# A change to a kernel

A Trainium2 kernel in raw Bass for eight cores. Each change is traced through the code before it is run; then its result is given, and at the end why.

## The inputs

From the reference program:

~~~python
kernel_name = 'mk_dlrm_tower_d1_rec_r8_fe93c4'
~~~

The reference program's inputs, by name, type and shape, before any split over the cores:

~~~text
dense_ctx: float32 [2048, 16]
ids: int32 [2048, 27]
tbl_0: float32 [1000, 128]
tbl_1: float32 [1250, 128]
tbl_2: float32 [1000, 128]
tbl_3: float32 [1000, 128]
tbl_4: float32 [12500, 128]
tbl_5: float32 [1250, 128]
tbl_6: float32 [1000, 128]
tbl_7: float32 [1000, 128]
tbl_8: float32 [12500, 128]
tbl_9: float32 [125000, 128]
tbl_10: float32 [12500, 128]
tbl_11: float32 [1000, 128]
tbl_12: float32 [1000, 128]
tbl_13: float32 [12500, 128]
tbl_14: float32 [12500, 128]
tbl_15: float32 [12500, 128]
tbl_16: float32 [1250, 128]
tbl_17: float32 [12500, 128]
tbl_18: float32 [1000, 128]
tbl_19: float32 [12500, 128]
tbl_20: float32 [1000, 128]
tbl_21: float32 [1000, 128]
tbl_22: float32 [1000, 128]
tbl_23: float32 [1000, 128]
tbl_24: float32 [12500, 128]
tbl_25: float32 [1000, 128]
tbl_26: float32 [1000, 128]
W_top1: float32 [367, 512]
b_top1: float32 [512]
W_top2: float32 [512, 256]
b_top2: float32 [256]
W_top3: float32 [256, 1]
~~~

## The kernel

This version passes the check below. Lines that stand in the diff are not repeated here, as marked.

~~~python
from contextlib import ExitStack
import numpy as np
import concourse.bass as bass
from concourse import mybir
F32 = mybir.dt.float32
F32R = mybir.dt.float32r
I32 = mybir.dt.int32
ALU = mybir.AluOpType
ACT = mybir.ActivationFunctionType
P = 128
CORES = 8
BATCH = 2048
B = BATCH // CORES
HALVES = B // P
F = 27
D = 128
CTX = 16
H1, H2 = 512, 256
PAIRS = F * (F - 1) // 2
ROWS = 1000
CHUNKS = -(-ROWS // P)
ONE_HOT = (2, 3, 11, 12, 20, 21, 22, 23, 25, 26)
UNIT = 2
HOT_UNITS = len(ONE_HOT) // UNIT
RAW_SLOTS = 4
SPLIT_SLOTS = 4
HOT_SLOTS = 3
ACT_CHUNKS = (0, 2, 2, 1, 2)
GATHERED = tuple(f for f in range(F) if f not in ONE_HOT)
SIZES = (4, 4, 4, 4, 1)
assert sum(SIZES) == len(GATHERED)
ROW_ORDER = [(h, k) for h in range(HALVES) for k in range(len(SIZES))]
# ... lines 33 to 86 stand in the diff
    ctx = ExitStack()
    with ctx:
        def sb(name, shape, dt=F32):
            return ctx.enter_context(nc.sbuf_tensor(name, shape, dt))
        def psum(name, shape):
            return ctx.enter_context(nc.psum_tensor(name, shape, F32))
        def sem(name):
            return ctx.enter_context(nc.semaphore(name))
# ... lines 95 to 101 stand in the diff
        tab_hi = sb("tab_hi", [P, SPLIT_SLOTS, CHUNKS * D], F32R)
        tab_lo = sb("tab_lo", [P, SPLIT_SLOTS, CHUNKS * D], F32R)
        one_hot = sb("one_hot", [P, HOT_SLOTS, CHUNKS, UNIT * B], F32R)
# ... lines 105 to 131 stand in the diff
        gathered = [[sem(f"gathered{h}_{k}") for k in range(len(SIZES))] for h in range(HALVES)]
        stored = sem("stored")
        ident_zero = sem("ident_zero")
        ident_done = sem("ident_done")
        row_done = sem("row_done")
        ones_done = sem("ones_done")
        x_pads_done = sem("x_pads_done")
        z_pads_done = sem("z_pads_done")
        oh_ready = sem("oh_ready")
        oh_act_ready = sem("oh_act_ready")
        distance_done = sem("distance_done")
        minus_row_done = sem("minus_row_done")
# ... lines 144 to 210 stand in the diff
                load_table(i)
                if i + 1 < HOT_UNITS:
                    load_hot_ids(i + 1)
            sp.wait_ge(z_pads_done, 1)
            for q in range(4):
                sp.dma_start(z[32 * q + CTX_ROW:32 * q + CTX_ROW + CTX // 4, 0, :],
# ... lines 217 to 232 stand in the diff
            pool.wait_ge(ident_zero, 1)
            pool.affine_select(out=ident[:, :], in_=ident[:, :], compare_op=ALU.not_equal, fill=1.0,
                               base=0, pattern=[[-1, P]], channel_multiplier=1).then_inc(ident_done, 1)
            pool.iota(row_of[:, :], pattern=[[1, CHUNKS]], base=0, channel_multiplier=CHUNKS,
                      allow_small_or_imprecise_dtypes=True).then_inc(row_done, 1)
            pool.memset(x[:, :, F:FS], 0.0).then_inc(x_pads_done, 1)
            pool.wait_ge(ids_loaded, 16)
            for h, k in ROW_ORDER:
                for f in ROW_UNITS[k]:
                    pool.indirect_dma_start(
                        out=rows[:, h, GATHERED.index(f), :], out_offset=None, in_=tables[f][:, :],
                        in_offset=bass.IndirectOffsetOnAxis(ap=ids_sb[:, h, f:f + 1], axis=0),
# ... lines 245 to 254 stand in the diff
                    dve.wait_ge(hot_done, UNIT * (u - HOT_SLOTS + 1))
# ... lines 256 to 302 stand in the diff
            act.activation(minus_row[:, :], row_of[:, :], ACT.Copy, scale=-1.0).then_inc(minus_row_done, 1)
            def compare(u):
                act.wait_ge(minus_row_done, 1)
                act.wait_ge(hot_ids_loaded[u], 16)
                if u >= HOT_SLOTS:
                    act.wait_ge(hot_done, UNIT * (u - HOT_SLOTS + 1))
                chunks = range(CHUNKS - ACT_CHUNKS[u], CHUNKS)
                for c in chunks:
                    act.activation(one_hot[:, u % HOT_SLOTS, c, :], hot_ids_sb[:, u, :], ACT.Abs,
                                   bias=minus_row[:, c:c + 1]).then_inc(distance_done, 1)
                for n, c in enumerate(chunks):
# ... lines 314 to 335 stand in the diff
                         banks[:, X_BANKS[at % len(X_BANKS)], 0:len(unit) * ns].rearrange("p (f b) -> p b f", b=ns)
                         ).then_inc(x_out, 1)
            def copy_hot(u):
                act.wait_ge(hot_done, UNIT * (u + 1))
                copy_x(ONE_HOT[UNIT * u:UNIT * u + UNIT], 0, B, FILLS.index(("hot", u)))
            def copy_rows(h, k):
# ... lines 342 to 361 stand in the diff
                at = FILLS.index(fill)
                if at >= len(X_BANKS):
                    pe.wait_ge(x_out, at - len(X_BANKS) + 1)
                return banks[:, X_BANKS[at % len(X_BANKS)], :]
            def hot_unit(u):
                dst = bank_free(("hot", u))
                whole = u < WHOLE_UNITS
                for i in range(UNIT):
                    table = UNIT * u + i
                    slot = (table - WHOLE) % SPLIT_SLOTS
                    if whole:
                        pe.wait_ge(raw_loaded[table], 16)
                        parts = [raw[:, table, :]]
                    else:
                        pe.wait_ge(tab_lo_done, table - WHOLE + 1)
                        parts = [tab_hi[:, slot, :], tab_lo[:, slot, :]]
                    for c in range(CHUNKS):
                        if i == 0:
                            own = CHUNKS - ACT_CHUNKS[u]
                            if c < own:
                                pe.wait_ge(oh_ready, CHUNKS * u - sum(ACT_CHUNKS[:u]) + c + 1)
                            else:
                                pe.wait_ge(oh_act_ready, sum(ACT_CHUNKS[:u]) + c - own + 1)
                        hot = one_hot[:, u % HOT_SLOTS, c, i * B:(i + 1) * B]
                        if whole:
                            hot = hot.bitcast(F32)
                        for n, part in enumerate(parts):
                            last = pe.matmul(dst[:, i * B:(i + 1) * B], part[:, c * D:(c + 1) * D], hot,
                                             start=(c == n == 0), stop=(c == CHUNKS - 1 and n == len(parts) - 1))
                    last.then_inc(hot_done, 1)
            def row_unit(h, k):
                dst = bank_free(("row", h, k))
                pe.wait_ge(gathered[h][k], 16 * len(ROW_UNITS[k]))
# ... lines 395 to 483 stand in the diff
    return at.reshape(P, J)
def kernel(**inputs):
    import concourse.bacc as bacc
    from concourse.bass_utils import run_bass_kernel_spmd as run
    nc = bacc.Bacc("TRN2", target_bir_lowering=False, num_devices=CORES)
    arrays = [{} for _ in range(CORES)]
    def given(name, of_core):
        for core in range(CORES):
            arrays[core]["in_" + name] = of_core[core]
        a = of_core[0]
        return nc.dram_tensor("in_" + name, a.shape, mybir.dt.from_np(a.dtype), kind="ExternalInput").ap()
    def repeated(name, a):
        return given(name, [np.ascontiguousarray(a)] * CORES)
    def split(name, a, axis, shape):
        return given(name, [np.ascontiguousarray(part).reshape(shape) for part in np.split(a, CORES, axis)])
    ids = np.asarray(inputs["ids"])
    w1 = np.asarray(inputs["W_top1"])
    b1 = np.asarray(inputs["b_top1"])
    joined = np.concatenate([w1, np.zeros((1, H1), w1.dtype), b1[None]])
    hot = [np.asarray(inputs[f"tbl_{f}"]) for f in ONE_HOT]
    pad = np.zeros((P * CHUNKS - ROWS, D), hot[0].dtype)
    hot_tables = np.stack([np.concatenate([t, pad]).reshape(P, CHUNKS * D) for t in hot])
    args = [split("ids", ids, 0, (B, F)),
            split("hot_ids", ids.T[list(ONE_HOT)], 1, (HOT_UNITS, UNIT * B)),
            split("ctx_t", np.asarray(inputs["dense_ctx"]).T, 1, (CTX, B)),
            {f: repeated(f"tbl_{f}", inputs[f"tbl_{f}"]) for f in GATHERED},
            repeated("hot_tables", hot_tables), repeated("w1z", joined[w1_rows()]),
            repeated("W_top2", inputs["W_top2"]), repeated("b_top2", inputs["b_top2"]),
            repeated("W_top3", inputs["W_top3"])]
    out = nc.dram_tensor("out_0", (B, 1), F32, kind="ExternalOutput").ap()
    build(nc, *args, out)
    r = run(nc, arrays, core_ids=list(range(CORES)))
    return np.concatenate([r.results[core]["out_0"] for core in range(CORES)])
~~~

## The check

Each version is built for the chip and then run in the instruction-level simulator with its race detector on. The run must end, and the outputs must be finite and agree with the reference within bounds. A version can fail by a data race, a semaphore race, a deadlock, NaN or inf, wrong values, a read of memory that it has not written, or a refusal by the build. The simulator fills memory that was never written with NaN and refuses most reads of bytes that still belong to an earlier tile.

## Change 1, to the kernel above

~~~diff
--- before.py
+++ after.py
@@ -33,54 +33,30 @@
 ROW_UNITS = [GATHERED[sum(SIZES[:k]):sum(SIZES[:k + 1])] for k in range(len(SIZES))]
 COLUMNS = ONE_HOT + GATHERED
 FS = 32
-J = 4
-PAINT = [[(0, F, 1), (1, F, 2), (2, F, 6), (3, F, 0)],
-         [(0, 20, 4), (1, 24, 5), (2, 12, 2), (3, 16, 3)],
-         [(0, 4, 0), (1, 8, 1)]]
+J = 7
+MOVING = 4 * J
 CTX_ROW = F
 BIAS_SLOT = (3, FS - 1, 0)
 GROUPS_BANK = 4
 BANKS = 8
-BATCH_BANKS = [(range(5, 8), range(0, 2), range(5, 8)), (range(0, 2), range(2, 5), range(5, 8))]
-X_BANKS = (2, 3, 4)
-L1_BANK = (0, 5)
-TURN_BANKS = ((1, 2), (6, 7))
-L2_BANK = (3, 4)
-BATCHES = [(h, b) for h in range(HALVES) for b in range(len(BATCH_BANKS[h]))]
-assert all(4 * GROUPS_BANK * sum(map(len, banks)) == P for banks in BATCH_BANKS)
-ACT_SAMPLES = [(0, 1), (0, 1)]
-DVE_SAMPLES = [(2, 3), (2, 3)]
-Z_PARTS = (slice(0, 1), slice(1, J))
-TURNS = len(TURN_BANKS[0])
+BATCH_BANKS = (range(2, 5), range(5, 8), range(2, 4))
+X_BANKS = (0, 1)
+L1_BANKS = (5, 6)
+TURN_BANKS = (7, 3)
+L2_BANK = 4
+Y_BANK = 0
+assert 4 * GROUPS_BANK * sum(map(len, BATCH_BANKS)) == P
+COPIES = 8
+ACT_SAMPLES = (0, 1)
+DVE_SAMPLES = (2, 3)
+TURNS = len(TURN_BANKS)
 TURN = H1 // TURNS
 WHOLE_UNITS = 1
 WHOLE = WHOLE_UNITS * UNIT
 assert WHOLE <= RAW_SLOTS
-W1_PART = CHUNKS * D // H1
-W1_PARTS = J // W1_PART
-W1_RAW = len(ONE_HOT)
-W2_RAW = W1_RAW + W1_PARTS
-assert H1 // P * H2 == CHUNKS * D
-PE_ORDER = [("hot", 0), ("hot", 1), ("row", 0, 0), ("hot", 2), ("row", 0, 1), ("row", 0, 2), ("hot", 3),
-    ("row", 0, 3), ("hot", 4), ("row", 0, 4), ("row", 1, 0), ("row", 1, 1), ("gram", 0, 0),
-    ("gram", 0, 1), ("row", 1, 2), ("gram", 0, 2), ("row", 1, 3), ("row", 1, 4),
-    ("gram", 1, 0), ("gram", 1, 1), ("gram", 1, 2), ("l1", 0), ("l1lo", 0),
-    ("bias", 0), ("bias", 1), ("l1", 1), ("turn", 0, 0), ("turn", 0, 1), ("l1lo", 1), ("l2", 0, 0),
-    ("turn", 1, 0), ("turn", 1, 1), ("l2", 0, 1), ("l2lo", 0), ("l2", 1, 0), ("l2", 1, 1), ("l2lo", 1)]
-ACT_ORDER = [("compare", 1), ("compare", 2), ("hi", 2), ("hi", 3), ("hot", 0), ("compare", 3),
-    ("hi", 4), ("hi", 5), ("hot", 1), ("hi", 6), ("row", 0, 0), ("hi", 7), ("hot", 2), ("row", 0, 1), ("hi", 8),
-    ("row", 0, 2), ("hi", 9), ("compare", 4), ("hot", 3), ("row", 0, 3), ("w1hi", 0),
-    ("w1hi", 1), ("hot", 4), ("row", 0, 4), ("row", 1, 0), ("w2hi",), ("b2hi",), ("row", 1, 1), ("z", 0, 0),
-    ("z", 0, 1), ("row", 1, 2), ("row", 1, 3), ("row", 1, 4), ("z", 0, 2),
-    ("z", 1, 0), ("z", 1, 1), ("z", 1, 2), ("relu", 0, 0), ("relu", 0, 1), ("h1hi", 0, 0), ("h1hi", 0, 1),
-    ("relu", 1, 0), ("relu", 1, 1), ("h1hi", 1, 0), ("h1hi", 1, 1)]
-DVE_ORDER = [("compare", 0, range(8)), ("compare", 1, range(6)), ("compare", 2, range(6)), ("lo", 2), ("lo", 3),
-    ("compare", 3, range(5)), ("lo", 4), ("compare", 3, range(5, 7)), ("lo", 5), ("lo", 6), ("lo", 7),
-    ("compare", 4, range(6)), ("lo", 8), ("lo", 9), ("w1lo", 0), ("w1lo", 1),
-    ("w2lo",), ("b2lo",), ("z", 0, 0), ("z", 0, 1), ("z", 0, 2), ("zsplit", 0), ("z", 1, 0), ("z", 1, 1),
-    ("z", 1, 2), ("zsplit", 1), ("h1lo", 0, 0), ("h1lo", 0, 1), ("h1lo", 1, 0), ("h1lo", 1, 1),
-    ("l3", 0), ("l3", 1)]
-FILLS = [s for s in PE_ORDER if s[0] in ("hot", "row")]
+FILLS = (("hot", 0), ("hot", 1), ("row", 0, 0), ("hot", 2), ("row", 0, 1), ("row", 0, 2), ("hot", 3),
+         ("row", 0, 3), ("hot", 4), ("row", 0, 4), ("row", 1, 0), ("row", 1, 1), ("row", 1, 2), ("row", 1, 3),
+         ("row", 1, 4))
 def fills_of(h):
     return 1 + max(i for i, s in enumerate(FILLS) if s[0] == "hot" or s[1] <= h)
 def build(nc, ids, hot_ids, ctx_t, tables, hot_tables, w1z, w2, b2, w3, out):
@@ -95,7 +71,7 @@
         ident = sb("ident", [P, P])
         row_of = sb("row_of", [P, CHUNKS])
         minus_row = sb("minus_row", [P, CHUNKS])
-        ones = sb("ones", [1, P], F32R)
+        ones = sb("ones", [1, P])
         ids_sb = sb("ids_sb", [P, HALVES, F], I32)
         hot_ids_sb = sb("hot_ids_sb", [P, HOT_UNITS, UNIT * B], I32)
         raw = sb("raw", [P, RAW_SLOTS, CHUNKS * D])
@@ -105,27 +81,25 @@
         rows = sb("rows", [P, HALVES, len(GATHERED), D])
         x = sb("x", [P, B, FS])
         z = sb("z", [P, J, B])
-        z_hi = sb("z_hi", [P, J, B], F32R)
-        z_lo = sb("z_lo", [P, J, B], F32R)
-        w1_hi = sb("w1_hi", [P, J, H1], F32R)
-        w1_lo = sb("w1_lo", [P, J, H1], F32R)
-        w2_hi = sb("w2_hi", [P, H1 // P, H2], F32R)
-        w2_lo = sb("w2_lo", [P, H1 // P, H2], F32R)
-        b2_hi = sb("b2_hi", [1, H2], F32R)
-        b2_lo = sb("b2_lo", [1, H2], F32R)
+        w1 = sb("w1", [P, J, H1])
+        w2_sb = sb("w2_sb", [P, H1 // P, H2])
+        b2_sb = sb("b2_sb", [1, H2])
         w3_sb = sb("w3_sb", [P, H2])
         h1 = sb("h1", [P, HALVES, H1])
-        b2_sb = h1[0:1, HALVES - 1, 0:H2]
-        h1_hi = sb("h1_hi", [P, HALVES, H1 // P, P], F32R)
-        h1_lo = sb("h1_lo", [P, HALVES, H1 // P, P], F32R)
+        h1_t = sb("h1_t", [P, HALVES, H1 // P, P])
+        h2 = sb("h2", [P, H2])
         y = sb("y", [P, HALVES])
+        y_t = sb("y_t", [HALVES, P])
         banks = psum("banks", [P, BANKS, 512])
-        l1_ps = [banks[:, bank, 0:H1] for bank in L1_BANK]
-        l2_ps = [banks[:, bank, 0:H2] for bank in L2_BANK]
-        turn_ps = [[banks[:, bank, 0:TURN] for bank in turns] for turns in TURN_BANKS]
+        l1_ps = [banks[:, bank, 0:TURN] for bank in L1_BANKS]
+        l2_ps = banks[:, L2_BANK, 0:H2]
+        turn_ps = [banks[:, bank, 0:TURN] for bank in TURN_BANKS]
+        y_ps = banks[0:HALVES, Y_BANK, 0:P]
         ids_loaded = sem("ids_loaded")
         hot_ids_loaded = [sem(f"hot_ids_loaded{u}") for u in range(HOT_UNITS)]
         raw_loaded = [sem(f"raw_loaded{i}") for i in range(RAW_SLOTS)]
+        w1_loaded = sem("w1_loaded")
+        w2_loaded = sem("w2_loaded")
         b2_loaded = sem("b2_loaded")
         w3_loaded = sem("w3_loaded")
         ctx_loaded = sem("ctx_loaded")
@@ -144,67 +118,51 @@
         hot_done = sem("hot_done")
         tab_hi_done = sem("tab_hi_done")
         tab_lo_done = sem("tab_lo_done")
-        w1_hi_done = sem("w1_hi_done")
-        w1_lo_done = sem("w1_lo_done")
-        w2_hi_done = sem("w2_hi_done")
-        w2_lo_done = sem("w2_lo_done")
-        b2_hi_done = sem("b2_hi_done")
-        b2_lo_done = sem("b2_lo_done")
         transposed = sem("transposed")
         x_out = sem("x_out")
         gram_ready = sem("gram_ready")
-        z_act = [sem(f"z_act{h}") for h in range(HALVES)]
-        z_dve = [sem(f"z_dve{h}") for h in range(HALVES)]
-        z_hi_done = sem("z_hi_done")
-        z_lo_done = sem("z_lo_done")
+        z_act = sem("z_act")
+        z_dve = sem("z_dve")
         l1_ready = sem("l1_ready")
-        relu_done = sem("relu_done")
+        relu_done = [sem(f"relu_done{t}") for t in range(TURNS)]
         turned = sem("turned")
-        h1_hi_done = sem("h1_hi_done")
-        h1_lo_done = sem("h1_lo_done")
+        h1_t_done = [sem(f"h1_t_done{t}") for t in range(TURNS)]
         l2_ready = sem("l2_ready")
         y_done = sem("y_done")
+        y_turned = sem("y_turned")
+        y_t_done = sem("y_t_done")
         def half(h):
             return slice(h * P, (h + 1) * P)
-        def raw_weights(i, columns):
-            return raw[:, i % RAW_SLOTS, :].rearrange("p (a n) -> p a n", n=columns)
         def first_sample(h, b):
-            return h * P + 4 * GROUPS_BANK * sum(map(len, BATCH_BANKS[h][:b]))
+            return h * P + 4 * GROUPS_BANK * sum(map(len, BATCH_BANKS[:b]))
         def copy_pairs(engine, copy, h, b, samples, signal):
-            at, own = BATCHES.index((h, b)), BATCH_BANKS[h][b]
+            own = BATCH_BANKS[b]
             s0, ns = first_sample(h, b), 4 * GROUPS_BANK * len(own)
-            src = banks[:, own[0]:own[-1] + 1, 0:GROUPS_BANK * 4 * F].rearrange("p a (g s m) -> p a g s m",
-                                                                              g=GROUPS_BANK, s=4)
+            src = banks[:, own[0]:own[-1] + 1, 0:GROUPS_BANK * 4 * MOVING].rearrange(
+                "p a (g s m) -> p a g s m", g=GROUPS_BANK, s=4)
             dst = z[:, :, s0:s0 + ns].rearrange("p j (a g s) -> p a g s j", g=GROUPS_BANK, s=4)
-            engine.wait_ge(gram_ready, at + 1)
-            steps = len(PAINT) * len(samples)
-            for layer, rects in enumerate(PAINT):
-                for n, s in enumerate(samples):
-                    if layer:
-                        engine.wait_ge(signal[h], steps * b + (layer - 1) * len(samples) + n + 1)
-                    for q, nr, group in rects:
-                        c, nj = group * J, min(J, F - group * J)
-                        last = copy(dst[32 * q:32 * q + nr, :, :, s, 0:nj], src[32 * s:32 * s + nr, :, :, s, c:c + nj])
-                    last.then_inc(signal[h], 1)
+            engine.wait_ge(gram_ready, len(BATCH_BANKS) * h + b + 1)
+            for s in samples:
+                for q in range(4):
+                    last = copy(dst[32 * q:32 * q + F, :, :, s, :],
+                                src[32 * s:32 * s + F, :, :, s, q * J:(q + 1) * J])
+            last.then_inc(signal, 1)
         def wait_copied(engine, h, b):
-            engine.wait_ge(z_act[h], len(PAINT) * len(ACT_SAMPLES[h]) * (b + 1))
-            engine.wait_ge(z_dve[h], len(PAINT) * len(DVE_SAMPLES[h]) * (b + 1))
+            engine.wait_ge(z_act, len(BATCH_BANKS) * h + b + 1)
+            engine.wait_ge(z_dve, len(BATCH_BANKS) * h + b + 1)
         block = ctx.enter_context(nc.Block())
         @block.sync
         def _(sp):
             def load_hot_ids(u):
                 sp.dma_start(hot_ids_sb[:, u, :],
                              hot_ids[u:u + 1, :].to_broadcast([P, UNIT * B])).then_inc(hot_ids_loaded[u], 16)
-            def load_raw(i, values):
+            def load_table(i):
                 before = i - RAW_SLOTS
                 if 0 <= before < WHOLE:
                     sp.wait_ge(hot_done, before + 1)
                 elif before >= 0:
                     sp.wait_ge(tab_lo_done, before - WHOLE + 1)
-                sp.dma_start(raw[:, i % RAW_SLOTS, :].rearrange("p (a n) -> p a n", n=values.shape[-1]),
-                             values).then_inc(raw_loaded[i % RAW_SLOTS], 16)
-            def load_table(i):
-                load_raw(i, hot_tables[i, :, :].unsqueeze(1))
+                sp.dma_start(raw[:, i % RAW_SLOTS, :], hot_tables[i, :, :]).then_inc(raw_loaded[i % RAW_SLOTS], 16)
             sp.dma_start(ids_sb[:, :, :], ids.rearrange("(h p) f -> p h f", p=P)).then_inc(ids_loaded, 16)
             load_hot_ids(0)
             for i in range(RAW_SLOTS):
@@ -217,16 +175,13 @@
                              ctx_t[q * CTX // 4:(q + 1) * CTX // 4, :]).then_inc(ctx_loaded, 16)
             for i in range(RAW_SLOTS, len(ONE_HOT)):
                 load_table(i)
-            for n in range(W1_PARTS):
-                load_raw(W1_RAW + n, w1z[:, n * W1_PART:(n + 1) * W1_PART, :])
-            load_raw(W2_RAW, w2.rearrange("(k p) n -> p k n", p=P))
-            sp.dma_start(b2_sb, b2.unsqueeze(0)).then_inc(b2_loaded, 16)
+            sp.dma_start(w1[:, :, :], w1z).then_inc(w1_loaded, 16)
+            sp.dma_start(b2_sb[:, :], b2.unsqueeze(0)).then_inc(b2_loaded, 16)
+            sp.dma_start(w2_sb[:, :, :], w2.rearrange("(k p) n -> p k n", p=P)).then_inc(w2_loaded, 16)
             sp.dma_start(w3_sb[:, :], w3.rearrange("k o -> o k").to_broadcast([P, H2])).then_inc(w3_loaded, 16)
-            for h in range(HALVES):
-                sp.wait_ge(y_done, h + 1)
-                with nc.allow_non_contiguous_dma(reason="one result a partition"):
-                    sp.dma_start(out[half(h), :], y[:, h:h + 1]).then_inc(stored, 16)
-            sp.wait_ge(stored, 16 * HALVES)
+            sp.wait_ge(y_t_done, 1)
+            sp.dma_start(out.rearrange("(h p) o -> h (p o)", p=P), y_t[:, :]).then_inc(stored, 16)
+            sp.wait_ge(stored, 16)
         @block.gpsimd
         def _(pool):
             pool.memset(ident[:, :], 0.0).then_inc(ident_zero, 1)
@@ -245,10 +200,6 @@
                     ).then_inc(gathered[h][k], 16)
         @block.vector
         def _(dve):
-            dve.memset(z[:, :, :], 1.0).then_inc(z_pads_done, 1)
-            dve.wait_ge(z_pads_done, 1)
-            dve.tensor_copy(ones[:, :], z[0:1, 0, 0:P]).then_inc(ones_done, 1)
-            dve.wait_ge(row_done, 1)
             def compare(u, chunks):
                 dve.wait_ge(hot_ids_loaded[u], 16)
                 if u >= HOT_SLOTS:
@@ -256,47 +207,59 @@
                 for c in chunks:
                     dve.tensor_scalar(one_hot[:, u % HOT_SLOTS, c, :], hot_ids_sb[:, u, :],
                                       row_of[:, c:c + 1], None, ALU.is_equal).then_inc(oh_ready, 1)
-            def low_part(lo, whole, hi):
-                return dve.tensor_tensor(lo, whole, hi.bitcast(F32), ALU.subtract)
             def split_table(i):
                 dve.wait_ge(tab_hi_done, i - WHOLE + 1)
                 slot = (i - WHOLE) % SPLIT_SLOTS
-                low_part(tab_lo[:, slot, :], raw[:, i % RAW_SLOTS, :], tab_hi[:, slot, :]).then_inc(tab_lo_done, 1)
-            def split_w1(n):
-                dve.wait_ge(w1_hi_done, n + 1)
-                part = slice(n * W1_PART, (n + 1) * W1_PART)
-                low_part(w1_lo[:, part, :], raw_weights(W1_RAW + n, H1), w1_hi[:, part, :]).then_inc(w1_lo_done, 1)
-            def split_w2():
-                dve.wait_ge(w2_hi_done, 1)
-                low_part(w2_lo[:, :, :], raw_weights(W2_RAW, H2), w2_hi[:, :, :]).then_inc(w2_lo_done, 1)
-            def split_b2():
-                dve.wait_ge(b2_hi_done, 1)
-                low_part(b2_lo[:, :], b2_sb, b2_hi[:, :]).then_inc(b2_lo_done, 1)
+                dve.tensor_tensor(tab_lo[:, slot, :], raw[:, i % RAW_SLOTS, :], tab_hi[:, slot, :].bitcast(F32),
+                                  ALU.subtract).then_inc(tab_lo_done, 1)
             def copy_z(h, b):
-                copy_pairs(dve, dve.tensor_copy, h, b, DVE_SAMPLES[h], z_dve)
-            def split_z(h):
-                wait_copied(dve, h, len(BATCH_BANKS[h]) - 1)
-                dve.wait_ge(ctx_loaded, 16 * 4)
-                for part in Z_PARTS:
-                    dve.tensor_copy(z_hi[:, part, half(h)], z[:, part, half(h)]).then_inc(z_hi_done, 1)
-                dve.wait_ge(z_hi_done, len(Z_PARTS) * (h + 1))
-                dve.tensor_tensor(z_lo[:, :, half(h)], z[:, :, half(h)], z_hi[:, :, half(h)].bitcast(F32),
-                                  ALU.subtract).then_inc(z_lo_done, 1)
-            def split_h1(h, t):
-                dve.wait_ge(h1_hi_done, TURNS * h + t + 1)
-                k = slice(t * TURN // P, (t + 1) * TURN // P)
-                dve.tensor_tensor(h1_lo[:, h, k, :], turn_ps[h][t].rearrange("p (k b) -> p k b", b=P),
-                                  h1_hi[:, h, k, :].bitcast(F32), ALU.subtract).then_inc(h1_lo_done, 1)
+                copy_pairs(dve, dve.tensor_copy, h, b, DVE_SAMPLES, z_dve)
+            def relu_h1(h):
+                dve.wait_ge(l1_ready, TURNS * h + 2)
+                dve.tensor_scalar_max(h1[:, h, TURN:H1], l1_ps[1], 0.0).then_inc(relu_done[1], 1)
+            def copy_h1_t(h):
+                dve.wait_ge(turned, TURNS * h + 2)
+                dve.tensor_copy(h1_t[:, h, TURN // P:H1 // P, :],
+                                turn_ps[1].rearrange("p (k b) -> p k b", b=P)).then_inc(h1_t_done[1], 1)
             def layer3(h):
-                if h == 0:
-                    dve.wait_ge(w3_loaded, 16)
+                dve.wait_ge(w3_loaded, 16)
+                if h:
+                    dve.wait_ge(y_done, h)
                 dve.wait_ge(l2_ready, h + 1)
-                dve.scalar_tensor_tensor(h1[:, h, 0:H2], l2_ps[h], 0.0, w3_sb[:, :], ALU.max, ALU.mult,
+                dve.scalar_tensor_tensor(h2[:, :], l2_ps, 0.0, w3_sb[:, :], ALU.max, ALU.mult,
                                          accum_out=y[:, h:h + 1]).then_inc(y_done, 1)
-            steps = {"compare": compare, "lo": split_table, "w1lo": split_w1, "w2lo": split_w2, "b2lo": split_b2, "z": copy_z,
-                     "zsplit": split_z, "h1lo": split_h1, "l3": layer3}
-            for kind, *at in DVE_ORDER:
-                steps[kind](*at)
+            dve.memset(ones[:, :], 1.0).then_inc(ones_done, 1)
+            dve.memset(z[:, :, :], 1.0).then_inc(z_pads_done, 1)
+            dve.wait_ge(row_done, 1)
+            compare(0, range(8))
+            compare(1, range(6))
+            compare(2, range(6))
+            split_table(2)
+            split_table(3)
+            compare(3, range(5))
+            split_table(4)
+            compare(3, range(5, 7))
+            split_table(5)
+            split_table(6)
+            split_table(7)
+            compare(4, range(6))
+            split_table(8)
+            split_table(9)
+            dve.wait_ge(z_pads_done, 1)
+            copy_z(0, 0)
+            copy_z(0, 1)
+            copy_z(0, 2)
+            relu_h1(0)
+            copy_h1_t(0)
+            layer3(0)
+            copy_z(1, 0)
+            copy_z(1, 1)
+            copy_z(1, 2)
+            relu_h1(1)
+            copy_h1_t(1)
+            layer3(1)
+            dve.wait_ge(y_turned, 1)
+            dve.tensor_copy(y_t[:, :], y_ps).then_inc(y_t_done, 1)
         @block.scalar
         def _(act):
             act.wait_ge(row_done, 1)
@@ -314,22 +277,11 @@
                     act.wait_ge(distance_done, sum(ACT_CHUNKS[:u]) + n + 1)
                     at = one_hot[:, u % HOT_SLOTS, c, :]
                     act.activation(at, at.bitcast(F32), ACT.Relu, bias=1.0, scale=-1.0).then_inc(oh_act_ready, 1)
-            def wait_raw(i):
+            def split_table(i):
                 act.wait_ge(raw_loaded[i % RAW_SLOTS], 16 * (i // RAW_SLOTS + 1))
-            def split_table(i):
-                wait_raw(i)
                 if i - WHOLE >= SPLIT_SLOTS:
                     act.wait_ge(hot_done, i - SPLIT_SLOTS + 1)
                 act.copy(tab_hi[:, (i - WHOLE) % SPLIT_SLOTS, :], raw[:, i % RAW_SLOTS, :]).then_inc(tab_hi_done, 1)
-            def split_w1(n):
-                wait_raw(W1_RAW + n)
-                act.copy(w1_hi[:, n * W1_PART:(n + 1) * W1_PART, :], raw_weights(W1_RAW + n, H1)).then_inc(w1_hi_done, 1)
-            def split_w2():
-                wait_raw(W2_RAW)
-                act.copy(w2_hi[:, :, :], raw_weights(W2_RAW, H2)).then_inc(w2_hi_done, 1)
-            def split_b2():
-                act.wait_ge(b2_loaded, 16)
-                act.copy(b2_hi[:, :], b2_sb).then_inc(b2_hi_done, 1)
             def copy_x(unit, s0, ns, at):
                 c = COLUMNS.index(unit[0])
                 act.copy(x[:, s0:s0 + ns, c:c + len(unit)],
@@ -342,20 +294,52 @@
                 act.wait_ge(transposed, ROW_ORDER.index((h, k)) + 1)
                 copy_x(ROW_UNITS[k], h * P, P, FILLS.index(("row", h, k)))
             def copy_z(h, b):
-                copy_pairs(act, act.copy, h, b, ACT_SAMPLES[h], z_act)
-            def relu_h1(h, t):
-                act.wait_ge(l1_ready, h + 1)
-                part = slice(t * TURN, (t + 1) * TURN)
-                act.activation(h1[:, h, part], l1_ps[h][:, part], ACT.Relu).then_inc(relu_done, 1)
-            def split_h1(h, t):
-                act.wait_ge(turned, TURNS * h + t + 1)
-                k = slice(t * TURN // P, (t + 1) * TURN // P)
-                act.copy(h1_hi[:, h, k, :],
-                         turn_ps[h][t].rearrange("p (k b) -> p k b", b=P)).then_inc(h1_hi_done, 1)
-            steps = {"compare": compare, "hi": split_table, "w1hi": split_w1, "w2hi": split_w2, "b2hi": split_b2, "hot": copy_hot, "row": copy_rows,
-                     "z": copy_z, "relu": relu_h1, "h1hi": split_h1}
-            for kind, *at in ACT_ORDER:
-                steps[kind](*at)
+                copy_pairs(act, act.copy, h, b, ACT_SAMPLES, z_act)
+            def relu_h1(h):
+                act.wait_ge(l1_ready, TURNS * h + 1)
+                act.activation(h1[:, h, 0:TURN], l1_ps[0], ACT.Relu).then_inc(relu_done[0], 1)
+            def copy_h1_t(h):
+                act.wait_ge(turned, TURNS * h + 1)
+                act.copy(h1_t[:, h, 0:TURN // P, :],
+                         turn_ps[0].rearrange("p (k b) -> p k b", b=P)).then_inc(h1_t_done[0], 1)
+            compare(1)
+            compare(2)
+            split_table(2)
+            split_table(3)
+            copy_hot(0)
+            compare(3)
+            split_table(4)
+            split_table(5)
+            copy_hot(1)
+            split_table(6)
+            copy_rows(0, 0)
+            split_table(7)
+            copy_hot(2)
+            copy_rows(0, 1)
+            split_table(8)
+            copy_rows(0, 2)
+            split_table(9)
+            compare(4)
+            copy_hot(3)
+            copy_rows(0, 3)
+            copy_hot(4)
+            copy_rows(0, 4)
+            copy_rows(1, 0)
+            copy_rows(1, 1)
+            act.wait_ge(z_pads_done, 1)
+            copy_z(0, 0)
+            copy_z(0, 1)
+            copy_rows(1, 2)
+            copy_z(0, 2)
+            copy_rows(1, 3)
+            relu_h1(0)
+            copy_h1_t(0)
+            copy_rows(1, 4)
+            copy_z(1, 0)
+            copy_z(1, 1)
+            copy_z(1, 2)
+            relu_h1(1)
+            copy_h1_t(1)
         @block.tensor
         def _(pe):
             def bank_free(fill):
@@ -395,89 +379,94 @@
                 for i, f in enumerate(ROW_UNITS[k]):
                     last = pe.transpose(dst[:, i * P:(i + 1) * P], rows[:, h, GATHERED.index(f), :], ident[:, :])
                 last.then_inc(transposed, 1)
-            def samples(s0, features):
-                return x[:, s0:s0 + 4, features]
             def gram(h, b):
-                if (h, b) == (0, 0):
-                    pe.wait_ge(x_pads_done, 1)
                 pe.wait_ge(x_out, fills_of(h))
-                before = [batch for batch in BATCHES[:BATCHES.index((h, b))]
-                          if {*BATCH_BANKS[batch[0]][batch[1]]} & {*BATCH_BANKS[h][b]}]
-                if before:
-                    wait_copied(pe, *before[-1])
                 s0 = first_sample(h, b)
-                for bank in BATCH_BANKS[h][b]:
+                for bank in BATCH_BANKS[b]:
                     for g in range(GROUPS_BANK):
-                        last = pe.matmul(banks[:, bank, g * 4 * F:(g + 1) * 4 * F],
-                                         samples(s0, slice(0, FS)).rearrange("p b f -> p (b f)"),
-                                         samples(s0, slice(0, F)), start=True, stop=True)
+                        last = pe.matmul(banks[:, bank, g * 4 * MOVING:(g + 1) * 4 * MOVING],
+                                         x[:, s0:s0 + 4, :].rearrange("p b f -> p (b f)"),
+                                         x[:, s0:s0 + 4, 0:MOVING], start=True, stop=True)
                         s0 += 4
                 last.then_inc(gram_ready, 1)
             def layer1(h):
                 if h == 0:
-                    pe.wait_ge(w1_lo_done, W1_PARTS)
-                wait_copied(pe, 1, 2 * h)
-                for n, part in enumerate(Z_PARTS):
-                    pe.wait_ge(z_hi_done, len(Z_PARTS) * h + n + 1)
-                    for j in range(part.start, part.stop):
-                        pe.matmul(l1_ps[h], z_hi[:, j, half(h)], w1_hi[:, j, :], start=(j == 0), stop=False)
-                        pe.matmul(l1_ps[h], z_hi[:, j, half(h)], w1_lo[:, j, :], start=False, stop=False)
-            def layer1_low(h):
-                pe.wait_ge(z_lo_done, h + 1)
-                for j in range(J):
-                    last = pe.matmul(l1_ps[h], z_lo[:, j, half(h)], w1_hi[:, j, :], start=False, stop=(j == J - 1))
-                last.then_inc(l1_ready, 1)
+                    pe.wait_ge(w1_loaded, 16)
+                    pe.wait_ge(ctx_loaded, 16 * 4)
+                wait_copied(pe, h, 2)
+                for t in range(TURNS):
+                    for j in range(J):
+                        last = pe.matmul(l1_ps[t], z[:, j, half(h)], w1[:, j, t * TURN:(t + 1) * TURN],
+                                         start=(j == 0), stop=(j == J - 1))
+                    last.then_inc(l1_ready, 1)
             def turn_h1(h, t):
-                wait_copied(pe, 1, h + 1)
-                pe.wait_ge(relu_done, TURNS * h + t + 1)
+                pe.wait_ge(relu_done[t], h + 1)
                 for k in range(TURN // P):
-                    last = pe.transpose(turn_ps[h][t][:, k * P:(k + 1) * P],
+                    last = pe.transpose(turn_ps[t][:, k * P:(k + 1) * P],
                                         h1[:, h, t * TURN + k * P:t * TURN + (k + 1) * P], ident[:, :])
                 last.then_inc(turned, 1)
             def bias2(h):
                 if h == 0:
                     pe.wait_ge(ones_done, 1)
-                    pe.wait_ge(b2_lo_done, 1)
-                wait_copied(pe, 1, 1)
-                pe.matmul(l2_ps[h], ones[:, :], b2_hi[:, :], start=True, stop=False)
-                pe.matmul(l2_ps[h], ones[:, :], b2_lo[:, :], start=False, stop=False)
-            def layer2(h, t):
-                if (h, t) == (0, 0):
-                    pe.wait_ge(w2_lo_done, 1)
-                pe.wait_ge(h1_hi_done, TURNS * h + t + 1)
-                for k in range(t * TURN // P, (t + 1) * TURN // P):
-                    pe.matmul(l2_ps[h], h1_hi[:, h, k, :], w2_hi[:, k, :], start=False, stop=False)
-                    pe.matmul(l2_ps[h], h1_hi[:, h, k, :], w2_lo[:, k, :], start=False, stop=False)
-            def layer2_low(h):
+                    pe.wait_ge(b2_loaded, 16)
+                pe.matmul(l2_ps, ones[:, :], b2_sb[:, :], start=True, stop=False)
+            def layer2(h):
+                if h == 0:
+                    pe.wait_ge(w2_loaded, 16)
                 for t in range(TURNS):
-                    pe.wait_ge(h1_lo_done, TURNS * h + t + 1)
+                    pe.wait_ge(h1_t_done[t], h + 1)
                     for k in range(t * TURN // P, (t + 1) * TURN // P):
-                        last = pe.matmul(l2_ps[h], h1_lo[:, h, k, :], w2_hi[:, k, :], start=False, stop=(k == H1 // P - 1))
+                        last = pe.matmul(l2_ps, h1_t[:, h, k, :], w2_sb[:, k, :], start=False, stop=(k == H1 // P - 1))
                 last.then_inc(l2_ready, 1)
             pe.wait_ge(ident_done, 1)
             for _ in range(11):
                 pe.matmul(banks[:, 0, 0:P], ident[:, :], ident[:, :], start=True, stop=True)
-            steps = {"hot": hot_unit, "row": row_unit, "gram": gram, "l1": layer1, "l1lo": layer1_low,
-                     "turn": turn_h1, "bias": bias2, "l2": layer2, "l2lo": layer2_low}
-            for kind, *at in PE_ORDER:
-                steps[kind](*at)
+            hot_unit(0)
+            hot_unit(1)
+            row_unit(0, 0)
+            hot_unit(2)
+            row_unit(0, 1)
+            row_unit(0, 2)
+            hot_unit(3)
+            row_unit(0, 3)
+            hot_unit(4)
+            row_unit(0, 4)
+            row_unit(1, 0)
+            row_unit(1, 1)
+            pe.wait_ge(x_pads_done, 1)
+            gram(0, 0)
+            gram(0, 1)
+            row_unit(1, 2)
+            wait_copied(pe, 0, 0)
+            gram(0, 2)
+            row_unit(1, 3)
+            layer1(0)
+            bias2(0)
+            turn_h1(0, 0)
+            turn_h1(0, 1)
+            row_unit(1, 4)
+            layer2(0)
+            pe.wait_ge(y_done, 1)
+            gram(1, 0)
+            gram(1, 1)
+            wait_copied(pe, 1, 0)
+            gram(1, 2)
+            layer1(1)
+            bias2(1)
+            turn_h1(1, 0)
+            turn_h1(1, 1)
+            layer2(1)
+            pe.wait_ge(y_done, 2)
+            pe.matmul(y_ps, y[:, :], ident[:, :], start=True, stop=True).then_inc(y_turned, 1)
 def w1_rows():
     unused, bias = PAIRS + CTX, PAIRS + CTX + 1
     at = np.full((4, FS, J), unused)
-    taken = set()
-    def take(q, n, j, m):
-        a, b = sorted((COLUMNS[n], COLUMNS[m]))
-        if n != m and (a, b) not in taken:
-            taken.add((a, b))
-            at[q, n, j] = a * F - a * (a + 1) // 2 + b - a - 1
-    group_of = np.zeros((4, F), int)
-    for layer in PAINT:
-        for q, nr, group in layer:
-            group_of[q, :nr] = group
     for q in range(4):
-        for n in range(F):
-            for m in range(group_of[q, n] * J, min((group_of[q, n] + 1) * J, F)):
-                take(q, n, m % J, m)
+        for j in range(J):
+            m = q * J + j
+            for n in range(m + 1, F):
+                a, b = sorted((COLUMNS[m], COLUMNS[n]))
+                at[q, n, j] = a * F - a * (a + 1) // 2 + b - a - 1
         at[q, CTX_ROW:CTX_ROW + CTX // 4, 0] = PAIRS + np.arange(q * CTX // 4, (q + 1) * CTX // 4)
     at[BIAS_SLOT] = bias
     assert sorted(at[at != unused]) == [*range(unused), bias]
~~~

### Trace

1. The diff in order.
   - Constants: `J` 4→7, new `MOVING = 28`, new bank maps, `X_BANKS = (0, 1)`, an explicit `FILLS`; PAINT and the order lists go.
   - Buffers: `ones` becomes F32. The hi/lo copies of z, W1, W2, b2 and h1 go; `w1`, `w2_sb`, `b2_sb`, `h1_t`, `h2`, `y_t` and `y_ps` come.
   - Semaphores: single `z_act`/`z_dve`, `relu_done[t]`, `h1_t_done[t]`, `w1_loaded`, `w2_loaded`, `y_turned`, `y_t_done`.
   - `copy_pairs`: four copies per sample, one increment per call.
   - SP: direct weight loads, one output store of `y_t`.
   - DVE, ACT, PE: straight-line schedules, fp32 layers, relu and turn copies split between ACT and DVE.
   - `w1_rows`: new index map.

2. Space and names. The removed buffers come to about 52 KB per partition and the added or resized ones to about 37 KB, so SBUF shrinks. `w1` is local beside parameter `w1z`, and `w2_sb` beside `w2`. `low_part`, `wait_raw`, `samples()` and `raw_weights` have no remaining caller in the printed code. `COPIES` is unused.

3. Gram shapes. `banks[:, bank, g*112:(g+1)*112]` with g=3 ends at 448, within the 512 fp32 of a bank. The moving operand `x[:, s0:s0+4, 0:28]` has 4·28 = 112 columns. Who writes column 27? `pool.memset(x[:, :, F:FS], 0.0)` covers 27..31, and `pe.wait_ge(x_pads_done, 1)` precedes `gram(0, 0)`. Samples: the batches hold 48, 48 and 32, summing to 128; starts are 0, 48, 96, then 128, 176, 224. No gap.

4. Copies into z. `dst[32q:32q+27, :, :, s, :]` takes `src[32s:32s+27, :, :, s, 7q:7q+7]`. For q=3 the columns are 21..27, all written by gram. The four q copies hit distinct partitions, so no painted overlap remains that would need the removed layer waits. Rows 27..30 of each quadrant belong to the context DMA and are untouched. ACT reads quadrants 0, 1 and DVE 2, 3; the Trainium skill's PSUM page says different quadrants of one bank may be accessed together. Only the last copy increments: ScalarE and VectorE queues are strict FIFO by that page, and the earlier copies write other bytes before it.

5. Is z initialised before the copies? DVE memsets z with `z_pads_done`; DVE waits on it before `copy_z(0, 0)`, ACT likewise, SP before the context DMA. Slots nobody overwrites hold 1.0. Partition 127, j=0 is `BIAS_SLOT`, so bias is 1·b1; other leftovers meet the zero row.

6. Weight map. For q, j: m = 7q+j, n from m+1 to 26. m=0 gives 26 pairs, m=13 gives 13, m=25 gives one, m=26 and 27 none: 351 = `PAIRS`, each once. z at partition 32q+n holds the product of features n and m, and the index uses sorted `COLUMNS`. `at.reshape(P, 7)` makes w1z [128, 7, 512], matching `w1`. The values agree.

7. Fill order. PE issues hot0, hot1, row00, hot2, row01, row02, hot3, row03, hot4, row04, row10..row14; ACT copies in the same sequence, equal to `FILLS`. Fill 2 waits x_out≥1, fill 14 waits ≥13. `fills_of(0)` = 10, `fills_of(1)` = 15. With two banks, at%2 reuses the bank that fill at-2 vacated, and the wait at-1 covers precisely that copy. Warm-up matmuls in bank 0 come first on PE and nobody reads them.

8. PSUM reuse, half 0.
   - gram(0,0) banks 2-4, gram(0,1) banks 5-7, gram(0,2) banks 2-3 after `wait_copied(pe, 0, 0)`.
   - layer1(0) in banks 5, 6 after z_act, z_dve ≥3.
   - bias2 in bank 4, turns in 7 and 3; all copied out by that same ≥3.
   - ACT relus bank 5 after l1_ready≥1 while PE writes bank 6; DVE relus 6 after ≥2. Separate banks.
   - The turn copies read 7 (ACT) and 3 (DVE).

   Bank 4 accumulates from `start=True` in bias2 through layer2; the turns and row_unit(1,4) between write other banks, so their clears do not reach it.

9. PSUM reuse, half 1. gram(1,0) overwrites 2-4: bank 4 is released by `pe.wait_ge(y_done, 1)`, bank 3 by `h1_t_done[1]≥1` in layer2(0), bank 2 by z counts ≥3. gram(1,1) overwrites 5-7: `relu_done[0]`, `relu_done[1]`, `h1_t_done[0]`, each waited on already. gram(1,2) waits z counts ≥4; layer1(1) waits ≥6, releasing banks 3-7 for layer 1, bias and turns. Is `y_ps` in bank 0 safe? Its last user was fill 14 (14%2 = 0), copied at x_out 15, which gram(1,0) awaited.

10. Progress. Could ACT's interleaving block PE? PE at row_unit(1,2) needs x_out≥11, given by copies before `copy_z`. gram(0,2) needs ACT and DVE copy (0,0), depending on gram_ready≥1. row_unit(1,4) needs x_out 13, from row12, which ACT copies before `copy_z(0, 2)`. ACT's relu_h1(0) follows layer1(0), whose waits include z_act≥3 (earlier on ACT) and z_dve≥3. ACT copy_h1_t(0) needs turned≥1, fed by its own relu. turn(0,1) needs DVE's relu, next on DVE after its three copies. layer3(0) needs l2_ready 1, then gram(1,0) needs row14, copied after copy_h1_t(0). Half 1 waits gram_ready 4..6, l1_ready 3, 4, turned 3, 4. No cycle appears.

11. One-hot and table pipeline. split_table(6) needs hot_done≥3 and follows copy_hot(1), which waited for 4; split_table(9) needs 6, after copy_hot(2) waited for 6. compare(4) needs 4. SP `load_table(9)` needs tab_lo_done≥4 (table 5), ahead on DVE. Raw slots are no longer reused for weights, so those loads need no release.

12. Semaphores. z_act, h1_t_done[0], relu_done[0] are raised by ACT only; z_dve, relu_done[1], h1_t_done[1], y_done by DVE only; l1_ready, turned by PE only. `ctx_loaded` is awaited at its full 64. Every new DMA semaphore has a single DMA. Separate per-t semaphores remove any two-engine ambiguity.

13. Tail. layer3(1) waits y_done≥1 before reusing `h2`. PE waits y_done≥2, then y [128,2] against ident [128,128] gives [2,128], fp32 in bank 0. DVE copies after `y_turned`, SP stores after `y_t_done`. Row h, column p maps to out[128h+p], matching `(h p) o -> h (p o)`. All operands are plain fp32, so layer precision does not fall.

14. Weighing. No fault emerged. The riskiest access is gram(1,0) overwriting bank 4, which DVE reads in layer3(0); `pe.wait_ge(y_done, 1)` closes it. The forecast is a pass, with a small remainder for build rules not visible here.

Verdict before the run: it passes the check (chance of passing: 88 in 100).

### Result

The version passed the check. It also gave the right result on a Trainium2 chip.

## Why change 1 passed

A near version failed with a data race:

~~~text
PsumBankConflict: PSUM bank conflict (core 0): Activation READ(banks) and the earlier DVE READ(banks) both use PSUM bank 5, partitions 0-31, and nothing orders them: the earlier instruction is DVE instruction #68 and engine Activation is only synchronized with DVE instructions through #67.
Prior Instruction I-290 : DVE TensorScalarPtr wait:S[l1_ready]>=1 out=[dt.float32@h1_set+256:[[1024, 128], [1, 256]]] in=[dt.float32@banks_set+2816:[[4096, 128], [1, 256]], 0] op0=AluOpType.max reverse0=False op1=AluOpType.bypass reverse1=False apply_transpose=False is_tensor_scalar_addr=False is_scalar_tensor_tensor=False is_tensor_tensor_scan=False negate_second_output=False  update:S[relu_done1]++1
[cut]
~~~

From that version to this one:

~~~diff
--- before.py
+++ after.py
@@ -42,6 +42,6 @@
 BATCH_BANKS = (range(2, 5), range(5, 8), range(2, 4))
 X_BANKS = (0, 1)
-L1_BANK = 5
-TURN_BANKS = (6, 7)
+L1_BANKS = (5, 6)
+TURN_BANKS = (7, 3)
 L2_BANK = 4
 Y_BANK = 0
@@ -92,5 +92,5 @@
         y_t = sb("y_t", [HALVES, P])
         banks = psum("banks", [P, BANKS, 512])
-        l1_ps = banks[:, L1_BANK, 0:H1]
+        l1_ps = [banks[:, bank, 0:TURN] for bank in L1_BANKS]
         l2_ps = banks[:, L2_BANK, 0:H2]
         turn_ps = [banks[:, bank, 0:TURN] for bank in TURN_BANKS]
@@ -216,6 +216,6 @@
                 copy_pairs(dve, dve.tensor_copy, h, b, DVE_SAMPLES, z_dve)
             def relu_h1(h):
-                dve.wait_ge(l1_ready, h + 1)
-                dve.tensor_scalar_max(h1[:, h, TURN:H1], l1_ps[:, TURN:H1], 0.0).then_inc(relu_done[1], 1)
+                dve.wait_ge(l1_ready, TURNS * h + 2)
+                dve.tensor_scalar_max(h1[:, h, TURN:H1], l1_ps[1], 0.0).then_inc(relu_done[1], 1)
             def copy_h1_t(h):
                 dve.wait_ge(turned, TURNS * h + 2)
@@ -297,6 +297,6 @@
                 copy_pairs(act, act.copy, h, b, ACT_SAMPLES, z_act)
             def relu_h1(h):
-                act.wait_ge(l1_ready, h + 1)
-                act.activation(h1[:, h, 0:TURN], l1_ps[:, 0:TURN], ACT.Relu).then_inc(relu_done[0], 1)
+                act.wait_ge(l1_ready, TURNS * h + 1)
+                act.activation(h1[:, h, 0:TURN], l1_ps[0], ACT.Relu).then_inc(relu_done[0], 1)
             def copy_h1_t(h):
                 act.wait_ge(turned, TURNS * h + 1)
@@ -395,7 +395,9 @@
                     pe.wait_ge(ctx_loaded, 16 * 4)
                 wait_copied(pe, h, 2)
-                for j in range(J):
-                    last = pe.matmul(l1_ps, z[:, j, half(h)], w1[:, j, :], start=(j == 0), stop=(j == J - 1))
-                last.then_inc(l1_ready, 1)
+                for t in range(TURNS):
+                    for j in range(J):
+                        last = pe.matmul(l1_ps[t], z[:, j, half(h)], w1[:, j, t * TURN:(t + 1) * TURN],
+                                         start=(j == 0), stop=(j == J - 1))
+                    last.then_inc(l1_ready, 1)
             def turn_h1(h, t):
                 pe.wait_ge(relu_done[t], h + 1)
~~~

The place where a near version broke is the first layer's PSUM output, whose relu is shared by two engines: ACT takes columns 0 to 255 and DVE the rest. Here each half has its own bank: `l1_ps = [banks[:, bank, 0:TURN] for bank in L1_BANKS]` with `L1_BANKS = (5, 6)`. `layer1` loops over `t` and increments `l1_ready` after each, so ACT waits for `TURNS * h + 1` and reads bank 5, while DVE waits for `TURNS * h + 2` and reads bank 6. PE's write of bank 6 beside ACT's read of bank 5 also stays in separate banks.

The near version kept the whole result in `L1_BANK = 5`, and both engines waited for the same `h + 1`. Its message names that pair: an Activation read and the DVE `TensorScalarPtr` that waits `S[l1_ready]>=1` and updates `relu_done1`, both in bank 5, partitions 0-31, with nothing ordering them. The columns are disjoint, yet the rule, from the PSUM skill page and the message alike, is bank by quadrant, and two reads count.

Splitting the bank moved the turns to `TURN_BANKS = (7, 3)`. Bank 3, used by `gram(0, 2)`, is free by `wait_copied(pe, h, 2)`; its next writer, `gram(1, 0)`, follows `layer2(0)`, which waits for `h1_t_done[1]`.

The trace in hindsight. The forecast was right. Step 8 decided it: ACT on bank 5 and DVE on bank 6, "Separate banks", with the turn copies in 7 and 3; step 9 released the same banks for the second half. Only the sizes in step 2 are false: by the printed shapes the removed buffers come to 42 KiB per partition, not about 52 KB, and the added or resized ones to 32 KiB, not about 37 KB; its conclusion that SBUF shrinks still holds. The result settles, for the simulator and for one chip run, the reuse of bank 4 behind `pe.wait_ge(y_done, 1)`, the progress argument of step 10 and the build rules left open in step 14. Step 14 ranked bank 4 as riskiest, whereas the near version broke at the relu read of bank 5, which step 8 had closed with the right reason.

To carry over. When a change splits the evacuation of one matmul result between ScalarE and VectorE on the same partitions, check that the two halves lie in different PSUM banks or that a wait orders the reads, since disjoint columns of one bank still conflict even when both only read.
